# A change to a kernel

A Trainium2 kernel in raw Bass. Each change is traced through the code before it is run; then its result is given, and at the end why.

## The inputs

From the reference program:

~~~python
kernel_name = 'mk_gnn_ffn_d4_gnn_r64_d198d8'
~~~

The reference program's inputs, by name, type and shape:

~~~text
x: float32 [128, 768]
src: int32 [4224]
dst: int32 [4224]
edge_weight: float32 [4224]
L0_gnn_W1: float32 [768, 6144]
L0_gnn_a_src1: float32 [8, 768]
L0_gnn_a_dst1: float32 [8, 768]
L0_gnn_b1: float32 [6144]
L0_gnn_W2: float32 [6144, 768]
L0_gnn_a_src2: float32 [1, 768]
L0_gnn_a_dst2: float32 [1, 768]
L0_gnn_b2: float32 [768]
L0_ffn_v_w: float32 [768]
L0_ffn_v_b: float32 []
L0_ffn_gate_w: float32 [768, 8]
L0_ffn_gate_b: float32 [8]
L0_ffn_w1: float32 [8, 768, 48]
L0_ffn_b1: float32 [8, 48]
L0_ffn_w2: float32 [8, 48, 768]
L0_ffn_b2: float32 [8, 768]
L0_ffn_out_w: float32 [2, 768]
L0_ffn_out_b: float32 [768]
L0_ffn_bk_scale: float32 [768]
L1_gnn_W: float32 [768, 768]
L1_gnn_b: float32 [768]
L1_ffn_Wg: float32 [768, 4]
L1_ffn_bg: float32 [4]
L1_ffn_Wge: float32 [4, 768, 8]
L1_ffn_bge: float32 [4, 8]
L1_ffn_W1: float32 [32, 768, 48]
L1_ffn_b1: float32 [32, 48]
L1_ffn_W2: float32 [32, 48, 768]
L1_ffn_b2: float32 [32, 768]
L2_gnn_Wd: float32 [768, 24]
L2_gnn_bd: float32 [24]
L2_gnn_Wu: float32 [24, 768]
L2_gnn_bu: float32 [768]
L2_gnn_W1: float32 [768, 256]
L2_gnn_b1: float32 [256]
L2_gnn_W2: float32 [256, 768]
L2_gnn_b2: float32 [768]
L2_ffn_w_in: float32 [64, 768]
L2_ffn_g_in: float32 [768]
L2_ffn_w_out: float32 [768, 32]
L2_ffn_g_out: float32 [32]
L3_gnn_W1: float32 [768, 768]
L3_gnn_b1: float32 [768]
L3_gnn_W2: float32 [768, 768]
L3_gnn_b2: float32 [768]
L3_ffn_wq: float32 [768, 768]
L3_ffn_bq: float32 [768]
L3_ffn_wk: float32 [768, 768]
L3_ffn_bk: float32 [768]
L3_ffn_wv: float32 [768, 768]
L3_ffn_bv: float32 [768]
L3_ffn_wo: float32 [768, 768]
L3_ffn_bo: float32 [768]
L3_ffn_ln1_g: float32 [768]
L3_ffn_ln1_b: float32 [768]
L3_ffn_ln2_g: float32 [768]
L3_ffn_ln2_b: float32 [768]
L3_ffn_fc1_w: float32 [48, 768]
L3_ffn_fc1_b: float32 [48]
L3_ffn_fc2_w: float32 [768, 48]
L3_ffn_fc2_b: float32 [768]
L3_ffn_r_ln_g: float32 [768]
L3_ffn_r_ln_b: float32 [768]
L3_ffn_r_in_w: float32 [512, 768]
L3_ffn_r_in_b: float32 [512]
L3_ffn_r_o1_w: float32 [512, 1024]
L3_ffn_r_o1_b: float32 [512]
L3_ffn_r_o2_w: float32 [256, 512]
L3_ffn_r_o2_b: float32 [256]
L3_ffn_r_o3_w: float32 [4, 256]
L3_ffn_r_o3_b: float32 [4]
L3_ffn_lra_down: float32 [3, 256, 768]
L3_ffn_lra_up: float32 [3, 768, 256]
~~~

## The kernel

This version passes the check below. Parts that the changes do not touch are left out, as marked.

~~~python
import concourse.bass as bass
from concourse import mybir
from contextlib import ExitStack
F32 = mybir.dt.float32
BF16 = mybir.dt.bfloat16
I32 = mybir.dt.int32
ALU = mybir.AluOpType
ACT = mybir.ActivationFunctionType
AX = mybir.AxisListType
P = 128
D = 768
C = D // P
UNIT = C * D
SLOTS = 8
EDGES = 4224
EC = EDGES // P
HEADS1 = 8
WIN = 512
# ... lines 19 to 26 left out
G1N, E1N = 4, 8
H0 = E0 * F0
H1N = G1N * E1N * F0
DOWN = 24
HID2 = 256
BIT = 32
RHD = 512
AH, AD = 12, 64
# ... lines 35 to 40 stand in the diff
for _name, _n in (("gat_b1", 48), ("bq", 6), ("bk", 6), ("ln1_g", 6), ("ln1_b", 6), ("r_ln_g", 6),
                  ("r_ln_b", 6), ("ln2_g", 6), ("ln2_b", 6), ("r_in_b", 4), ("r_o1_b", 4), ("r_o2_b", 2)):
# ... lines 43 to 47 left out
for _name, _n in (("l0_b1", H0), ("l2_b1", HID2), ("l0_gate", E0 + 1), ("l1_gate", G1N + G1N * E1N),
                  ("g_out", BIT), ("r_o3_b", 4)):
    ROWS[_name] = (_at, _at + _n)
    _at += _n
NROWS = _at
# ... lines 53 to 59 stand in the diff
    [("l2_w1", 0, P, C * HID2), ("l2_w2", 1536, P, 2 * D), ("l2_win", 3072, P, C * 2 * BIT),
     ("l2_wd", 3456, P, C * DOWN), ("l2_wu", 3600, DOWN + 1, D)],
    [("l3_w1", 0, P, UNIT)],
    [("l3_w2", 0, P, UNIT)],
    [("r_in", 0, P, C * RHD), ("r_o2", 3072, P, 4 * RHD // 2), ("r_o3", 4096, P, 8)],
    [("wq", 0, P, UNIT)],
    [("r_o1", 0, P, 8 * RHD), ("fc1", 8 * RHD, P, C * MLP)],
# ... lines 67 to 73 stand in the diff
(U_L0, U_L1, U_L1W1A, U_L1W1B, U_L1W2A, U_L1W2B, U_L2, U_L3A, U_L3B, U_RIN, U_Q, U_RO1, U_K, U_V,
 U_O, U_DOWN, U_UP) = range(len(UNITS))
def build(nc, a, out):
    ctx = ExitStack()
    with ctx:
        def sb(name, shape, dt=F32):
# ... lines 80 to 86 stand in the diff
        xT = sb("xT", [P, C, P])
        g1 = sb("g1", [P, D])
        g2 = sb("g2", [P, D])
        g3 = sb("g3", [P, D])
        g4 = sb("g4", [P, D])
        h1 = sb("h1", [P, 2 * D])
        h2 = sb("h2", [P, 2 * D])
        avec = sb("avec", [P, 2 * D])
        row0 = sb("row0", [P, D])
        row1 = sb("row1", [P, D])
# ... lines 97 to 111 left out
        rstd = sb("rstd", [P, 1])
        mhalf2 = sb("mhalf2", [P, 2])
# ... lines 114 to 120 stand in the diff
        desc = sb("desc", [P, E1N])
        comb = sb("comb", [P, 44])
# ... lines 123 to 126 left out
        zT = sb("zT", [P, P])
        idx = sb("idx", [P, 2, EC], I32)
# ... lines 129 to 131 left out
        ps = ctx.enter_context(nc.psum_tensor("ps", [P, 8 * WIN], F32))
        def bank(n, w=WIN, off=0, rows_=P):
            return ps[0:rows_, n * WIN + off:n * WIN + off + w]
        def head_psum(par):
            return ps[:, 0:D] if par == 0 else ps[:, WIN + 256:WIN + 256 + D]
        def score_ps(at):
            return ps[:, at * P:(at + 1) * P] if at < 10 else ps[:, (at + 2) * P:(at + 3) * P]
# ... lines 139 to 157 stand in the diff
                S[name] = sem(name)
            return S[name]
        for name in ("x_in w1_second_in w1_first0_in w1_first1_in w1_first2_in w1_first3_in w1_first4_in cols_in graph_in small_in avec_in w1_in0 w1_in1 w2_in0 w2_in1 w2_used hprod "
# ... lines 161 to 164 left out
        for n in range(SLOTS):
            s(f"slot{n}_in")
        landed, filled = [], [0] * SLOTS
        for u, parts in enumerate(UNITS):
            slot = (FIRST_SLOT + u) % SLOTS
            filled[slot] += 16 * len(parts)
            landed.append((slot, filled[slot]))
        released = [("l0_weights_used", 1), ("rows_ps", 6), ("hid_mm", 3), ("hid_mm", 5), ("w2a_used", 1),
                    ("rows_ps", 8), ("rows_ps", 10), ("early_ps", 5), ("rows_ps", 14)]
        def unit(u, name, rearr=None, **kw):
# ... lines 175 to 181 stand in the diff
            slot, value = landed[u]
            eng.wait_ge(S[f"slot{slot}_in"], value)
        cell_at = {}
        def cell(name, n=1):
            if name not in cell_at:
                cell_at[name] = sum(w for _, w in cell_at.values()), n
            lo, w = cell_at[name]
            assert w == n and lo + n <= 128
# ... lines 190 to 195 stand in the diff
        lower, upper = slice(0, MLP + 1), slice(64, 64 + MLP + 1)
        woT, wo_mid = h1[:, 512:512 + C * BIT], h1[0:2 * BIT, D:D + EVEN]
# ... lines 198 to 201 left out
        def node_psum(n):
            return bank(6 + n, EVEN, 128 * n)
        def early_T(c):
            return bank((4, 5, 0)[c // 2], P, c % 2 * P)
        def bits_T(n, w=D // 4, off=0):
# ... lines 207 to 212 stand in the diff
        wuT, up_first = attnT[:].rearrange("p a b -> p (a b)")[:, 0:C * (DOWN + 1)], att[0:DOWN + 1].rearrange("p a b -> p (a b)")
        def col(name, i=None, n=1):
            lo, hi = COLS[name]
            return cols[:, lo:hi] if i is None else cols[:, lo + i:lo + i + n]
        def row(name):
            lo, hi = ROWS[name]
            return rows[:, lo:hi]
# ... lines 220 to 227 left out
        def first_chunk(c):
            return f"w1_first{c}_in" if c < C - 1 else "w1_in0"
# ... lines 230 to 233 left out
        def _(sp):
            def load_avec(h):
                wait(sp, "alpha_ready", h)
                sp.dma_start(avec[:], a["gat_a"][bass.ds(h, 1), :].broadcast_to([P, 2 * D])).then_inc(S["avec_in"], 16)
# ... lines 238 to 249 stand in the diff
                load_avec(h)
                load_w2(h - 1, 1 - par)
# ... lines 252 to 267 stand in the diff
            load_w2(6, 0)
            sp.wait_ge(S["hprod"], 7)
# ... lines 270 to 272 left out
            for u in (U_L1, U_L1W1A, U_L1W1B, U_L2, U_L1W2A, U_L1W2B, *range(U_L3A, len(UNITS))):
                if u == U_L1:
                    sp.wait_ge(S["hprod"], 8)
                if u == U_L1W1A:
                    sp.wait_ge(S["w2_used"], 7)
                if u == U_L1W1B:
                    sp.wait_ge(S["hprod"], 9)
                if u == U_L2:
                    sp.wait_ge(s("edges_summed"), 1)
                if u >= SLOTS:
                    sp.wait_ge(s(released[u - SLOTS][0]), released[u - SLOTS][1])
                if u - SLOTS == U_L2:
                    sp.wait_ge(s("w_quantised"), 1)
                load_unit(u)
            for n, (lo, hi) in enumerate(HALVES):
                sp.wait_ge(s("result_ready"), n + 1)
                sp.dma_start(out[:, lo:hi], xb[:, lo:hi]).then_inc(S["out_done"], 16)
            sp.wait_ge(S["out_done"], 32)
        @block.gpsimd
        def _(pool):
            def link(ins):
                chained(pool, "pool_step", ins)
            def inverse_root(k, root=rstd[:], of=var[:], half=mhalf):
                pool.wait_ge(s("var_ready"), k)
                pool.tensor_tensor(root, of, half, ALU.pow).then_inc(s("rstd_ready"), 1)
# ... lines 298 to 307 left out
            pool.tensor_copy(iotab, iotai).then_inc(s("constants"), 1)
            pool.memset(ones[:], 1.0).then_inc(s("constants"), 1)
            pool.memset(zT[:], 1.0).then_inc(s("constants"), 1)
# ... lines 311 to 333 left out
            pool.wait_ge(S["small_in"], SMALL)
# ... lines 335 to 353 left out
            pool.memset(lin[:, E0 + 1:E0 + 7], -BIG).then_inc(s("bk_const"), 1)
# ... lines 355 to 358 left out
            pool.dma_start(g1[0:G1N * E1N, :], a["l1_b2"]).then_inc(s("in_b2"), 16)
# ... lines 360 to 363 left out
            pool.dma_start(g4[0:BIT, :], a["l2_wout"]).then_inc(s("in_wout"), 16)
# ... lines 365 to 370 left out
            pool.wait_ge(s("hid_ready"), 5)
# ... lines 372 to 380 left out
            pool.dma_start(row0[upper, EVEN:D], a["fc2"][:, EVEN:D]).then_inc(s("in_fc2"), 16)
# ... lines 382 to 388 left out
        def _(act):
            def copy(dst, src):
                return nc.scalar.activation(dst, src, ACT.Copy)
            def link(ins):
                chained(act, "act_step", ins)
# ... lines 394 to 405 left out
            def head_rows(h, par):
# ... lines 407 to 410 left out
                copy(h1[:, par * D:(par + 1) * D], head_psum(par)).then_inc(S["h_rows"], 1)
# ... lines 412 to 437 left out
            act.dma_start(row0[:], broadcast_row(a["gat_b2"], D)).then_inc(S["small_in"], 16)
# ... lines 439 to 445 stand in the diff
                step(h, h % 2)
            step(7, 1, last=True)
            act.wait_ge(s("gat2_first"), 1)
            copy(h1[:, 0:WIN], bank(4)).then_inc(s("gat2_rows"), 1)
# ... lines 450 to 459 left out
            act.wait_ge(s("hid_ready"), 1)
            nc.scalar.activation(h1[:, 0:H0], h1[:, 0:H0], ACT.Gelu_apprx_tanh).then_inc(s("gelued"), 1)
            act.wait_ge(s("hid_ps"), 1)
            copy(h1[:, H0:2 * H0], ps[:, 4 * WIN:4 * WIN + H0]).then_inc(s("hidT"), 1)
# ... lines 464 to 473 left out
            nc.scalar.activation(tk[:, 3, 0:G1N], tk[:, 3, 0:G1N], ACT.Exp).then_inc(s("top_exped"), 1)
            def hidden_gelu(g):
                act.wait_ge(s("hid_ready"), g + 2)
                nc.scalar.activation(h1[:, g * H0:(g + 1) * H0], h1[:, g * H0:(g + 1) * H0], ACT.Gelu) \
                    .then_inc(s("gelued"), 1)
            def hidden_T(g):
                act.wait_ge(s("hid_ps"), g + 2)
                copy(h2[:, g * H0:(g + 1) * H0], bank(4 + g % 2, H0)).then_inc(s("hidT"), 1)
# ... lines 482 to 489 left out
            act.wait_ge(s("early_ps"), 1)
# ... lines 491 to 496 left out
            act.wait_ge(s("early_ps"), 2)
# ... lines 498 to 501 left out
            act.wait_ge(s("mlp_ps"), 1)
            copy(fold_row, bank(7, MLP, 0, 2)).then_inc(s("mlp_copied"), 1)
# ... lines 504 to 507 left out
            for lo, hi in ((0, D // 2), (D // 2, D)):
                nc.scalar.activation(xn[:, lo:hi], x[:, lo:hi], ACT.Identity, bias=mv[:, 0:1], scale=-1.0) \
                    .then_inc(s("early_copied"), 1)
            for n, signal in enumerate(("T_outer_ready", "T_inner_ready", "T_outer_ready")):
                act.wait_ge(s("T_ps"), 16 + n)
                nc.scalar.activation(xT[:, 2 * n:2 * n + 2, :], bank((4, 5, 0)[n], 2 * P).rearrange("p (c n) -> p c n", n=P),
                                     ACT.Copy, scale=-1.0).then_inc(s(signal), 1)
            act.wait_ge(s("mlp_ps"), 2)
            copy(fold_rows, bank(1, 2 * MLP, P)).then_inc(s("mlp_copied"), 1)
# ... lines 517 to 520 left out
            nc.scalar.activation(gate, bit_psum(BIT, BIT), ACT.Silu, scale=cell("unit_in")).then_inc(s("gated"), 1)
            act.wait_ge(s("bits_ps"), 4)
            copy(zT[0:2 * BIT, :], bank(5, P, 0, 2 * BIT)).then_inc(s("early_copied"), 1)
            for n in range(2):
                act.wait_ge(s("early_ps"), 4 + n)
                copy(g1[:, n * EVEN:(n + 1) * EVEN], even(2, n)).then_inc(s("early_copied"), 1)
# ... lines 527 to 534 stand in the diff
            affine_T("zhatT_ps", xT[:].rearrange("p c n -> p (c n)"), "r_ln", "xrT")
            act.wait_ge(s("xb_ready"), 4)
            act.wait_ge(s("mlp_ps"), 4)
            for part in (lower, upper):
                copy(row1[part, 0:EVEN], ps[part, 2 * WIN:2 * WIN + EVEN]).then_inc(s("mlp_copied"), 1)
            affine_T("zhatT_ps", g1, "ln1", "xaT")
            for f in range(4):
                act.wait_ge(s("rin_ps"), f + 1)
                nc.scalar.activation(h1[:, f * P:(f + 1) * P], bank(f % 2, P), ACT.Gelu, bias=col("r_in_b", f)) \
                    .then_inc(s("eT_ready"), 1)
            act.wait_ge(s("mean_ps"), 1)
            nc.scalar.activation(mean_rows, bank(0), ACT.Copy, scale=1.0 / BIT).then_inc(s("mean_copied"), 1)
            for f in range(4):
                act.wait_ge(s("ro1_ps"), f + 1)
                nc.scalar.activation(h1[:, 512 + f * P:512 + (f + 1) * P], bank(6 + f % 2, P), ACT.Gelu,
                                     bias=col("r_o1_b", f)).then_inc(s("h1T_ready"), 1)
            for f in range(2):
                act.wait_ge(s("ro2_ps"), f + 1)
                nc.scalar.activation(h1[:, 1024 + f * P:1024 + (f + 1) * P], bank(f % 2, P), ACT.Gelu,
                                     bias=col("r_o2_b", f)).then_inc(s("h2T_ready"), 1)
            for h in range(AH):
# ... lines 556 to 559 left out
                nc.scalar.activation(h1[:, h * P:(h + 1) * P], score_ps(h), ACT.Exp,
                                     bias=cell("s_negmax", AH)[:, h:h + 1], scale=AD ** -0.5,
# ... lines 562 to 565 left out
            for n in (0, 2):
                act.wait_ge(s("oT_ps"), n + 1)
                copy(xT[:, 2 * n:2 * n + 2, :], bank(n, 2 * P).rearrange("p (c n) -> p c n", n=P)) \
                    .then_inc(s("o_outer_ready"), 1)
            nc.scalar.activation(cell("scrap"), mhalf[:], ACT.Gelu)
            for n in (0, 2):
                act.wait_ge(s("T_ps"), 22 + n)
                copy(xT[:, 2 * n:2 * n + 2, :], bank((6, 7, 4)[n], 2 * P).rearrange("p (c n) -> p c n", n=P)) \
                    .then_inc(s("T_outer_ready"), 1)
            act.wait_ge(s("mlp_rows"), 1)
            nc.scalar.activation(fold_rows[:, 0:MLP], fold_rows[:, MLP:2 * MLP], ACT.Gelu).then_inc(s("mlp_copied"), 1)
            act.wait_ge(s("mlp_ps"), 6)
            copy(zT[:], bank(5, P, 2 * P)).then_inc(s("mlp_copied"), 1)
# ... lines 579 to 585 stand in the diff
        def _(dve):
            def link(ins):
                chained(dve, "dve_step", ins)
# ... lines 589 to 613 left out
            def scaled(dst, product, bias):
                return nc.vector.scalar_tensor_tensor(out=dst, in0=product, scalar=rstd[:], in1=bias, op0=ALU.mult,
                                                      op1=ALU.add)
# ... lines 617 to 713 left out
            def weigh_edges(n):
                for at in range(20 * n, min(20 * n + 20, 3 * EC)):
                    e, k = at // 3, at % 3
                    last_ = nc.vector.tensor_scalar(oh_src[:, 1 + k, e, :], iotab, idxb[:, 1, e:e + 1], ewb[:, k, e:e + 1],
                                                    ALU.is_equal, ALU.mult)
                last_.then_inc(s("ew_rows"), 1)
# ... lines 720 to 734 left out
            dve.wait_ge(S["small_in"], SMALL)
# ... lines 736 to 748 left out
            nc.vector.tensor_copy(h1[:, WIN:D], bank(5, D - WIN)).then_inc(S["h_rows"], 1)
            wait(dve, "alpha_ready", 9)
            head_softmax(8, 0)
            def add_residual(k, at, base, worth_each=None):
                for n, (lo, hi) in enumerate(HALVES):
                    dve.wait_ge(s("rows_ps"), 2 * k - 1 + n)
                    part = ps[:, at + lo:at + hi]
# ... lines 756 to 835 left out
            dve.wait_ge(s("gate_ps"), 1)
# ... lines 837 to 844 left out
            def best_two():
                link(nc.vector.max(best, lin[:, 0:E0]))
                nc.vector.tensor_scalar(weight, lin[:, 0:E0], best[:, 0:1], None, ALU.subtract).then_inc(s("top_shifted"), 1)
                nc.vector.tensor_scalar(level, lin[:, E0:E0 + 1], 1.0, -5.0, ALU.min, ALU.max).then_inc(S["dve_step"], 1)
# ... lines 849 to 858 left out
            def expert_inputs():
                dve.wait_ge(s("hid_mm"), 1)
                scaled(h1[:, 0:H0], bank(0, H0), row("l0_b1")).then_inc(s("hid_ready"), 1)
# ... lines 862 to 920 left out
            part_T(4)
# ... lines 922 to 930 stand in the diff
            pick_first(3, lin[:, 0:G1N], 1, G1N)
            pick_second(lin[:, 0:G1N], 1, G1N)
            top_shares(3, comb[:, 32:36], 1, G1N)
            nc.vector.tensor_tensor(grouped(comb[:, 0:NG], G1N, E1N), grouped(comb[:, 0:NG], G1N, E1N),
                                    wide(comb[:, 32:36], G1N, E1N), ALU.mult).then_inc(s("comb_ready"), 1)
            dve.wait_ge(s("comb_ready"), 2)
# ... lines 937 to 943 stand in the diff
                nc.vector.tensor_tensor(v, v, wide(comb[:, E0 * g:E0 * g + E0], E0, F0), ALU.mult) \
# ... lines 945 to 957 left out
            w_in = unit(U_L2, "l2_win")
# ... lines 959 to 1003 left out
            largest, scale, square = cell("act_max"), cell("act_scale"), cell("square")
# ... lines 1005 to 1011 left out
            def integers(dst, tmp, n, parts):
# ... lines 1013 to 1017 left out
                for k, (lo, hi) in enumerate(cuts):
                    dve.wait_ge(S["dve_step"], used["dve_step"] - parts + k + 1)
# ... lines 1020 to 1056 left out
            nc.vector.tensor_scalar(adj_scaled[:], adj1T[:], rstd[:], None, ALU.mult).then_inc(s("adj_scaled"), 1)
            dve.wait_ge(s("early_ps"), 6)
            nc.vector.tensor_scalar(xn[:, 0:EVEN], node_psum(0), 0.0, None, ALU.max).then_inc(s("node_rows"), 1)
# ... lines 1060 to 1082 left out
            biased_T(g2[:], 2 * WIN, col("bq")).then_inc(s("q_ready"), 1)
            dve.wait_ge(s("k_ps"), 1)
            biased_T(g3[:], 4 * WIN, col("bk")).then_inc(s("k_ready"), 1)
            dve.wait_ge(s("ro3_ps"), 1)
            lg, bit, nbit, sel = cell("router_logits", 4), cell("bits", 2), cell("not_bits", 2), cell("selected", 3)
# ... lines 1088 to 1133 left out
            nc.vector.tensor_copy(xT[:, 2:4, :], bank(7, 2 * P).rearrange("p (c n) -> p c n", n=P)) \
# ... lines 1135 to 1137 left out
            link(nc.vector.tensor_scalar(shift, mv[:, 0:1], rstd[:], -1.0, ALU.mult, ALU.mult))
            dve.wait_ge(s("mlp_copied"), 2)
# ... lines 1140 to 1146 stand in the diff
            dve.wait_ge(s("mlp_copied"), 6)
            nc.vector.tensor_scalar(mlp.rearrange("p (a b) -> p a b", b=64)[:, :, 0:MLP],
                                    fold_rows[:, 0:MLP].unsqueeze(1).broadcast_to([P, 2, MLP]), bit[:, 1:2], None, ALU.mult) \
                .then_inc(s("mlp_rows"), 1)
# ... lines 1151 to 1157 stand in the diff
                dve.wait_ge(s("mlp_ps"), 7 + n)
                link(nc.vector.tensor_tensor(xb[:, n * EVEN:(n + 1) * EVEN], even(0, n), xb[:, n * EVEN:(n + 1) * EVEN],
                                             ALU.add))
# ... lines 1161 to 1165 left out
        def _(pe):
# ... lines 1167 to 1199 left out
            def wait_T(k, c):
                if c in (0, 4):
                    pe.wait_ge(s("T_outer_ready"), 2 * k - 1 + c // 4)
                if c == 2:
                    pe.wait_ge(s("T_inner_ready"), k)
            def turn_fc2():
                pe.wait_ge(s("in_fc2"), 32)
                pe.wait_ge(s("mlp_copied"), 2)
                for c in range(C):
                    last_ = tr(bank(7, MLP + 1, c * (MLP + 1)), row0[lower, c * P:(c + 1) * P],
                               ident[0:MLP + 1, 0:MLP + 1])
                last_.then_inc(s("mlp_ps"), 1)
            def product(k, u, name, at, signal, between=None):
                wait_unit(pe, u)
                w = unit(u, name, "p (c n) -> p c n", c=C)
                for lo, hi in HALVES:
                    if between is not None and lo > 0:
                        between()
                    for c in range(C):
                        if lo == 0:
                            wait_T(k, c)
                        last = mm(ps[:, at + lo:at + hi], xT[:, c, :], w[:, c, lo:hi], start=(c == 0), stop=(c == C - 1))
                    last.then_inc(s(signal), 1)
            def head_product(n, par, in_value, after_first=None, halfway=None):
                if n == 1:
                    pe.wait_ge(S["w1_second_in"], 16)
                else:
# ... lines 1227 to 1233 stand in the diff
                    if lo != parts[0][0]:
                        if after_first is not None:
                            after_first()
                        wait(pe, "h_rows", n)
                    for c in range(C):
                        if c == 3 and lo == parts[0][0] and halfway is not None:
                            halfway()
                        if n == 1 and c == 3 and lo == parts[0][0]:
                            pe.wait_ge(S["w1_in1"], in_value)
                        if n == 1 and c == 4 and lo == parts[0][0]:
                            score_row(0, 0)
                        if n == 1 and c == 3 and lo == parts[1][0]:
                            turn_attention(0)
                        last = mm(ps[:, at + lo:at + hi], xT[:, c, :], w[:, c, lo:hi], start=(c == 0), stop=(c == C - 1))
# ... lines 1248 to 1258 left out
            def aggregate_head(h, par):
# ... lines 1260 to 1262 left out
                for c in range(C):
                    last = mm(ps[:, 6 * WIN + c * P:6 * WIN + (c + 1) * P], h1[:, par * D + c * P:par * D + (c + 1) * P],
                              attnT[:, par, :], start=True, stop=True)
                last.then_inc(S["agg_ready"], 1)
            def head_second(n, par, in_value, chunks=range(C)):
# ... lines 1268 to 1274 stand in the diff
                                  w[:, c, lo:hi], start=(n == 0 and c == 0), stop=False)
                return last
# ... lines 1277 to 1286 left out
                aggregate_head(h, par)
                head_second(h - 1, 1 - par, w2_value).then_inc(S["w2_used"], 1)
# ... lines 1289 to 1295 stand in the diff
                for lo, hi in HALVES:
                    last = mm(ps[:, lo:hi], xT[:, c, :], w[:, c, lo:hi], start=(c == 0), stop=(c == C - 1))
            last.then_inc(S["hprod"], 1)
            def count_edges():
                pe.wait_ge(s("onehots"), 2)
                for e in range(EC):
                    last_ = mm(bank(3, P), oh_dst[:, e, :], oh_src[:, 0, e, :], start=(e == 0), stop=(e == EC - 1))
                last_.then_inc(s("counted"), 1)
# ... lines 1304 to 1317 left out
            head_second(6, 0, 64, range(4, C)).then_inc(S["w2_used"], 1)
            pe.wait_ge(s("ew_rows"), 5)
# ... lines 1320 to 1326 stand in the diff
                              start=False, stop=(c == C - 1))
                last.then_inc(s(signal), 1)
# ... lines 1329 to 1337 left out
            for lo, hi in HALVES:
                mm(ps[:, lo:hi], attnT[:, 0, :], h1[:, lo:hi], start=False, stop=True).then_inc(s("rows_ps"), 1)
# ... lines 1340 to 1351 left out
            last.then_inc(s("gate_ps"), 1)
# ... lines 1353 to 1365 left out
            hidden_first(5).then_inc(s("hid_mm"), 1)
# ... lines 1367 to 1397 left out
            w = unit(U_L2, "l2_w1", "p (c n) -> p c n", c=C)
# ... lines 1399 to 1406 left out
            product(3, U_L1, "l1_w", 0, "rows_ps")
            turn_adjacency(1, adj2T)
# ... lines 1409 to 1426 stand in the diff
                if g >= 2:
                    pe.wait_ge(s("hidT"), g)
                for c in range(3):
                    last_ = tr(bank(4 + g % 2, P, c * P), h1[:, g * H0 + c * P:g * H0 + (c + 1) * P], ident)
                last_.then_inc(s("hid_ps"), 1)
            def hidden_out(g, halves=HALVES):
# ... lines 1433 to 1435 left out
                weights = unit(u, name, "p (c n) -> p c n", c=C)
                for lo, hi in halves:
                    for c in range(3):
                        last_ = mm(ps[:, lo:hi], h2[:, g * H0 + c * P:g * H0 + (c + 1) * P],
                                   weights[:, 3 * (g % 2) + c, lo:hi], start=False, stop=(g == 3 and c == 2))
# ... lines 1441 to 1456 stand in the diff
            pe.wait_ge(s("constants"), 4)
            mm(bank(7, 1, P), ones[:], cell("w_abs", 2)[:, 0:1], start=True, stop=True)
# ... lines 1459 to 1461 left out
            turn_hidden(3)
# ... lines 1463 to 1467 left out
            last.then_inc(s("early_ps"), 1)
# ... lines 1469 to 1472 left out
            w = unit(U_L3A, "l3_w1", "p (c n) -> p c n", c=C)
            quarter = D // 4
            for c in range(C):
                for t in range(4):
                    last = mm(ps[t * BIT:(t + 1) * BIT, 3 * WIN:3 * WIN + quarter], woT[:, c * BIT:(c + 1) * BIT],
                              w[:, c, t * quarter:(t + 1) * quarter], start=(c == 0), stop=(c == C - 1),
                              tile_position=(0, t * BIT))
            last.then_inc(s("early_ps"), 1)
# ... lines 1481 to 1493 left out
            mm(bank(0, HID2), zT[0:DOWN + 1, :], up_first, start=False, stop=True).then_inc(s("l2_ps"), 1)
            pe.wait_ge(s("adj_ready"), 2)
            wait_unit(pe, U_RO1)
            def fold_mean(chunks):
                for c in chunks:
                    lo = COLS["ln2_g"][0] + c
                    last_ = mm(bank(7, MLP, 0, 2), cols[:, lo:lo + C + 1:C], fc1w[:, c, :], start=(c == 0), stop=(c == C - 1))
# ... lines 1501 to 1505 left out
            fold_mean(range(3, C)).then_inc(s("mlp_ps"), 1)
# ... lines 1507 to 1529 left out
            mm(bank(1, MLP, P + MLP), bias1[0:MLP, 1:2].broadcast_to([MLP, P]), ident[0:MLP, 0:MLP], start=False,
               stop=True).then_inc(s("mlp_ps"), 1)
# ... lines 1532 to 1538 left out
            def early(n, chunks):
                for c in chunks:
                    if n == 0:
                        wait_T(6, c)
                    last_ = mm(even(2, n), xT[:, c, :], w[:, c, n * EVEN:(n + 1) * EVEN], start=(c == 0), stop=False)
# ... lines 1544 to 1569 left out
            def early_out(n):
                return mm(even(2, n), zT[n * BIT:(n + 1) * BIT, :], wo_mid[n * BIT:(n + 1) * BIT, :], start=False, stop=True,
                          tile_position=(n * BIT, 0))
            pe.wait_ge(s("early_copied"), 5)
            early_out(0).then_inc(s("early_ps"), 2)
            early(1, range(2, C))
            early_out(1).then_inc(s("early_ps"), 1)
            pe.wait_ge(s("adj_scaled"), 1)
            for n in range(2):
                pe.wait_ge(s("early_copied"), 6 + n)
                mm(node_psum(n), adj_scaled[:], g1[:, n * EVEN:(n + 1) * EVEN], start=False, stop=True).then_inc(s("early_ps"), 1)
# ... lines 1581 to 1586 left out
                if c % 2:
                    last.then_inc(s("T_ps"), 1)
# ... lines 1589 to 1600 stand in the diff
            def product_T(weights, first_bank, outs, operand, signal, emptied=None, ready=None):
                chunks = weights.shape[1]
                for o in range(outs):
                    if emptied is not None and o >= 2:
                        pe.wait_ge(s(emptied), o - 1)
                    to = ps[:, first_bank * WIN + o * P:first_bank * WIN + (o + 1) * P]
                    if emptied is not None:
                        to = bank(first_bank + o % 2, P)
                    for c in range(chunks):
                        if o == 0 and ready is not None:
                            ready(c)
                        last_ = mm(to, weights[:, c, o * P:(o + 1) * P], operand(c), start=(c == 0), stop=(c == chunks - 1))
                    if emptied is not None or o == outs - 1:
                        last_.then_inc(s(signal), 1)
# ... lines 1615 to 1620 left out
            join_mlp(range(4, C)).then_inc(s("mlp_ps"), 1)
# ... lines 1622 to 1664 left out
            def turn_probabilities(g):
                pe.wait_ge(s("p_ready"), g + 1)
                for h in range(4):
                    last_ = tr(bank((4, 5, 3)[g], P, h * P), h1[:, (4 * g + h) * P:(4 * g + h + 1) * P], ident)
                last_.then_inc(s("pT_ps"), 1)
# ... lines 1670 to 1686 left out
            def heads_out(c):
                for half in range(2):
                    at = POSITION[2 * c + half]
                    last_ = mm(out_at(c)[half * AD:(half + 1) * AD],
# ... lines 1691 to 1703 left out
            w = unit(U_O, "wo", "p (c n) -> p c n", c=C)
            for lo, hi in HALVES:
                for c in range(C):
# ... lines 1707 to 1710 left out
                    last = mm(ps[:, 4 * WIN + lo:4 * WIN + hi], xT[:, c, :], w[:, c, lo:hi], start=(c == 0), stop=(c == C - 1))
                last.then_inc(s("wo_ps"), 1)
            for c in range(C):
                if c % 4 == 0:
                    pe.wait_ge(s("h_res"), 1 + c // 4)
# ... lines 1716 to 1737 stand in the diff
                   tile_position=(64 * n, 0)).then_inc(s("mlp_ps"), 1)
            for c in range(C):
                name, value = (("rank_lower", 1), ("rank_lower", 1), ("rank_lower", 2), ("rank_upper", 1), ("rank_upper", 2),
                               ("rank_upper", 2))[c]
                pe.wait_ge(s(name), value)
                last = tr(T_at(c), g4[:, c * P:(c + 1) * P], ident)
# ... lines 1744 to 1749 left out
def lay_out(np, i):
    a = {"x": i["x"], "edge_weight": i["edge_weight"].reshape(P, EC)}
    a["src"], a["dst"] = i["src"].reshape(P, EC), i["dst"].reshape(P, EC)
    a["gat_w1"] = i["L0_gnn_W1"].reshape(C, P, HEADS1, D).transpose(2, 1, 0, 3).reshape(HEADS1, P, UNIT)
    a["gat_w2"] = i["L0_gnn_W2"].reshape(HEADS1, C, P, D).transpose(0, 2, 1, 3).reshape(HEADS1, P, UNIT)
# ... lines 1755 to 1809 left out
~~~

## The check

Each version is built for the chip and then run in the instruction-level simulator with its race detector on. The run must end, and the outputs must be finite and agree with the reference within bounds. A version can fail by a data race, a semaphore race, a deadlock, NaN or inf, wrong values, a read of memory that it has not written, or a refusal by the build. The simulator fills memory that was never written with NaN and refuses most reads of bytes that still belong to an earlier tile. The race detector takes semaphore waits and drains, with what follows from them, as order. Queue order serves between TensorE's matmuls and transposes, except in the row-tile case below; on another engine it does not order a compute instruction's write after an earlier compute instruction's read, whatever the distance. It also counts as data races, when nothing orders them, two engines on one PSUM bank and 32-partition quadrant, reads included; two matmuls from different row tiles of one tiling mode into one bank and quadrant; and two Pool instructions in which different Q7 cores both read or both write the same 16 partitions, the cores being counted from each operand's start partition. A wait on an engine's compute instruction covers its earlier compute instructions. Most reads of SBUF or PSUM bytes last written under another tensor's name are refused, padding included.

## Change 1, to the kernel above

~~~diff
--- before.py
+++ after.py
@@ -35,6 +35,12 @@
 MLP = 48
 HALVES = ((0, WIN), (WIN, D))
 EVEN = D // 2
+N36 = G1N + G1N * E1N
+SLOT_AT, RING = [], 0
+for _k in range(SLOTS):
+    SLOT_AT.append(RING)
+    RING += UNIT + {2: C * N36, 7: C * MLP}.get(_k, 0)
+SHARED = {"gatew1": (0, N36), "l1f_w1a": (N36, N36 + D), "down": (MLP, MLP + D)}
 POSITION = [0, 4, 1, 5, 2, 6, 3, 7, 8, 10, 9, 11]
 COLS = {}
 _at = 0
@@ -53,7 +59,7 @@
 UNITS = [
     [("l0_w1", 0, P, C * H0), ("l0_w2", C * H0, P, 3 * D)],
     [("l1_w", 0, P, UNIT)],
-    [("l1f_w1a", 0, P, UNIT)],
+    [("l1f_w1a", 0, P, C * (N36 + D)), ("gatew1", 0, P, C * (N36 + D))],
     [("l1f_w1b", 0, P, UNIT)],
     [("l1f_w2a", 0, P, UNIT)],
     [("l1f_w2b", 0, P, UNIT)],
@@ -67,7 +73,7 @@
     [("wk", 0, P, UNIT)],
     [("wv", 0, P, UNIT)],
     [("wo", 0, P, UNIT)],
-    [("down", 0, P, UNIT)],
+    [("down", 0, P, C * (MLP + D))],
     [("up", 0, P, UNIT)],
 ]
 FIRST_SLOT = 0
@@ -80,7 +86,7 @@
             return ctx.enter_context(nc.sbuf_tensor(name, shape, dt))
         def sem(name):
             return ctx.enter_context(nc.semaphore(name))
-        ring = sb("ring", [P, SLOTS, UNIT])
+        ring = sb("ring", [P, RING])
         x = sb("x", [P, D])
         xb = sb("xb", [P, D])
         xn = sb("xn", [P, D])
@@ -114,7 +120,6 @@
         mhalf = mhalf2[:, 0:1]
         ones = sb("ones", [P, P])
         gatew = sb("gatew", [P, C * (E0 + 1)])
-        gatew1 = sb("gatew1", [P, C * (G1N + G1N * E1N)])
         lin = sb("lin", [P, 40])
         tk = sb("tk", [P, 5, 32])
         tks = sb("tks", [P, 2, 4])
@@ -139,19 +144,21 @@
         def hat_at(c):
             return bank(4 + c // 2, P, c % 2 * P) if c < 5 else bank(7, P)
         ident = shiftm[:, P:2 * P]
-        scratch = ring[:, 4:8, :].rearrange("p s n -> p (s n)").bitcast(BF16)
+        def slot_part(k, lo=0, hi=UNIT, parts=P):
+            return ring[0:parts, SLOT_AT[k] + lo:SLOT_AT[k] + hi]
+        scratch = slot_part(4, 0, 4 * UNIT).bitcast(BF16)
         n1h = EC * P
         oh_dst = scratch[:, 0:n1h].rearrange("p (e n) -> p e n", n=P)
         oh_src = scratch[:, n1h:5 * n1h].rearrange("p (k e n) -> p k e n", k=4, n=P)
         iotab = scratch[:, 5 * n1h:5 * n1h + P]
-        iotai = ring[:, 7, UNIT - P:UNIT].bitcast(I32)
+        iotai = slot_part(7, UNIT - P, UNIT).bitcast(I32)
         state = h2[:, 384:416]
         prod = h2[:, 512:672]
         w_in_q = g2[:, 256:448].bitcast(BF16)
         w_out_q = g3[0:BIT, 256:640].bitcast(BF16)
         bits = h2[:, 0:384].bitcast(BF16)
         bitsT = h2[:, 384:768].bitcast(BF16)
-        SMALL = 16 * 7
+        SMALL = 16 * 6
         S = {}
         def s(name):
             if name not in S:
@@ -175,7 +182,7 @@
             slot = landed[u][0]
             for part, c0, parts, n in UNITS[u]:
                 if part == name:
-                    v = ring[0:parts, slot, c0:c0 + n]
+                    v = slot_part(slot, c0, c0 + n, parts)
                     return v.rearrange(rearr, **kw) if rearr else v
             raise KeyError(name)
         def wait_unit(eng, u):
@@ -190,6 +197,8 @@
             return cells[:, lo:lo + n]
         twice, both_var, both_root = cell("twice"), cell("both_var", 2), cell("both_root", 2)
         fc1w = unit(U_RO1, "fc1", "p (c n) -> p c n", c=C)
+        fc1_down = unit(U_DOWN, "down", "p (c n) -> p c n", c=C)
+        down = fc1_down[:, :, MLP:MLP + D]
         fold_row = tk[0:2].rearrange("p a b -> p (a b)")[:, 0:MLP]
         fold_rows, mlp = att[:, 0, 0:2 * MLP], att[:, 1, :]
         fc2T = h1[:, 0:C * (MLP + 1)]
@@ -207,6 +216,8 @@
             return bank(4 + n, w, off)
         def bit_psum(n, off=0):
             return bank(1, n, off)
+        def rank_psum(n):
+            return bank(2 + n, EVEN, MLP if n == 0 else 0)
         def even(at, n):
             return bank(at + n, EVEN)
         adj_scaled = adj2T
@@ -238,12 +249,12 @@
             def load_w1(h, par):
                 if h >= 2:
                     sp.wait_ge(S["hprod"], h - 1)
-                sp.dma_start(ring[:, par, :], a["gat_w1"][bass.ds(h, 1)].rearrange("o p n -> (o p) n")) \
+                sp.dma_start(slot_part(par), a["gat_w1"][bass.ds(h, 1)].rearrange("o p n -> (o p) n")) \
                     .then_inc(S[f"w1_in{par}"], 16)
             def load_w2(h, par):
                 if h >= 2:
                     sp.wait_ge(S["w2_used"], h - 1)
-                sp.dma_start(ring[:, 2 + par, :], a["gat_w2"][bass.ds(h, 1)].rearrange("o p n -> (o p) n")) \
+                sp.dma_start(slot_part(2 + par), a["gat_w2"][bass.ds(h, 1)].rearrange("o p n -> (o p) n")) \
                     .then_inc(S[f"w2_in{par}"], 16)
             def load_step(h, par):
                 load_w1(h + 1, 1 - par)
@@ -252,16 +263,21 @@
             def load_unit(u):
                 slot = landed[u][0]
                 for name, c0, parts, n in UNITS[u]:
-                    sp.dma_start(ring[0:parts, slot, c0:c0 + n], a[name]).then_inc(S[f"slot{slot}_in"], 16)
+                    to, of = slot_part(slot, c0, c0 + n, parts), a[name]
+                    if name in SHARED:
+                        lo, hi = SHARED[name]
+                        to = to.rearrange("p (c n) -> p c n", c=C)[:, :, lo:hi]
+                        of = of.rearrange("p (c n) -> p c n", c=C)
+                    sp.dma_start(to, of).then_inc(S[f"slot{slot}_in"], 16)
             sp.dma_start(x[:], a["x"]).then_inc(S["x_in"], 16)
             w1_0 = a["gat_w1"][0:1].rearrange("o p n -> (o p) n")
             for c in range(C):
-                sp.dma_start(ring[:, 0, c * D:(c + 1) * D], w1_0[:, c * D:(c + 1) * D]).then_inc(S[first_chunk(c)], 16)
+                sp.dma_start(slot_part(0, c * D, (c + 1) * D), w1_0[:, c * D:(c + 1) * D]).then_inc(S[first_chunk(c)], 16)
             half = UNIT // 2
             w1_1 = a["gat_w1"][1:2].rearrange("o p n -> (o p) n")
-            sp.dma_start(ring[:, 1, 0:half], w1_1[:, 0:half]).then_inc(S["w1_second_in"], 16)
+            sp.dma_start(slot_part(1, 0, half), w1_1[:, 0:half]).then_inc(S["w1_second_in"], 16)
             load_avec(0)
-            sp.dma_start(ring[:, 1, half:UNIT], w1_1[:, half:UNIT]).then_inc(S["w1_in1"], 16)
+            sp.dma_start(slot_part(1, half, UNIT), w1_1[:, half:UNIT]).then_inc(S["w1_in1"], 16)
             for h in range(1, 7):
                 load_step(h, h % 2)
             load_avec(7)
@@ -439,7 +455,6 @@
             act.dma_start(row1[:], broadcast_row(a["l1_b"], D)).then_inc(S["small_in"], 16)
             act.dma_start(rows[:], broadcast_row(a["rows"], NROWS)).then_inc(S["small_in"], 16)
             act.dma_start(gatew[:], a["gatew"]).then_inc(S["small_in"], 16)
-            act.dma_start(gatew1[:], a["gatew1"]).then_inc(S["small_in"], 16)
             act.dma_start(bias1[0:DOWN, 0:1], a["bd"]).then_inc(S["small_in"], 16)
             act.dma_start(bias1[0:MLP, 1:2], a["fc1_b"]).then_inc(S["small_in"], 16)
             for h in range(2, 7):
@@ -527,8 +542,9 @@
             act.wait_ge(s("early_ps"), 7)
             nc.scalar.activation(xn[:, EVEN:D], node_psum(1), ACT.Relu).then_inc(s("early_copied"), 1)
             part_T(7)
+            act.wait_ge(s("early_ps"), 5)
             for c in range(C):
-                nc.scalar.activation(fc1w[:, c, :], fc1w[:, c, :], ACT.Copy, scale=col("ln2_g", c))
+                nc.scalar.activation(fc1_down[:, c, 0:MLP], fc1w[:, c, :], ACT.Copy, scale=col("ln2_g", c))
             act.wait_ge(s("mlp_ps"), 3)
             copy(fc2T, bank(7, C * (MLP + 1))).then_inc(s("mlp_copied"), 1)
             nc.scalar.activation(cell("scrap"), mhalf[:], ACT.Gelu)
@@ -579,7 +595,7 @@
             sel = cell("selected", 3)
             act.wait_ge(s("rank_ps"), 2)
             for k, lo, hi in ((1, EVEN, 512), (2, 512, D)):
-                nc.scalar.activation(g4[:, lo:hi], even(2, 1)[:, lo - EVEN:hi - EVEN], ACT.Copy, scale=sel[:, k:k + 1]) \
+                nc.scalar.activation(g4[:, lo:hi], rank_psum(1)[:, lo - EVEN:hi - EVEN], ACT.Copy, scale=sel[:, k:k + 1]) \
                     .then_inc(s("rank_upper"), 1)
             part_T(9)
         @block.vector
@@ -922,9 +938,9 @@
             whole_adjacency(1, adj2T)
             dve.wait_ge(s("constants"), 6)
             NG = G1N * E1N
-            dve.wait_ge(s("gate_ps"), 2)
+            dve.wait_ge(s("hid_mm"), 2)
             dve.wait_ge(s("rstd_ready"), 4)
-            link(scaled(lin[:, 0:G1N + NG], bank(7, G1N + NG), row("l1_gate")))
+            link(scaled(lin[:, 0:G1N + NG], bank(0, G1N + NG), row("l1_gate")))
             pick_first(2, lin[:, G1N:G1N + NG], G1N, E1N)
             pick_second(lin[:, G1N:G1N + NG], G1N, E1N)
             top_shares(2, comb[:, 0:NG], G1N, E1N)
@@ -937,7 +953,7 @@
             dve.wait_ge(s("in_l1_b1"), 16)
             def hidden_bias(g):
                 dve.wait_ge(s("hid_mm"), g + 2)
-                scaled(h1[:, g * H0:(g + 1) * H0], bank(g, H0), avec[:, g * H0:(g + 1) * H0]).then_inc(s("hid_ready"), 1)
+                scaled(h1[:, g * H0:(g + 1) * H0], bank(g, H0, N36 if g == 0 else 0), avec[:, g * H0:(g + 1) * H0]).then_inc(s("hid_ready"), 1)
             def hidden_scale(g):
                 dve.wait_ge(s("gelued"), g + 2)
                 v = grouped(h1[:, g * H0:(g + 1) * H0], E0, F0)
@@ -1140,7 +1156,7 @@
             link(nc.vector.scalar_tensor_tensor(out=fold_rows[:, MLP:2 * MLP], in0=fold_rows[:, 0:MLP], scalar=shift,
                                                 in1=fold_rows[:, MLP:2 * MLP], op0=ALU.mult, op1=ALU.add))
             dve.wait_ge(s("mlp_ps"), 5)
-            nc.vector.scalar_tensor_tensor(out=fold_rows[:, MLP:2 * MLP], in0=bank(5, MLP), scalar=rstd[:],
+            nc.vector.scalar_tensor_tensor(out=fold_rows[:, MLP:2 * MLP], in0=bank(2, MLP), scalar=rstd[:],
                                            in1=fold_rows[:, MLP:2 * MLP], op0=ALU.mult, op1=ALU.add) \
                 .then_inc(s("mlp_rows"), 1)
             link(nc.vector.tensor_copy(mlp, bit[:, 1:2].broadcast_to([P, P])))
@@ -1151,7 +1167,7 @@
             link(nc.vector.tensor_tensor(xb[:], x[:], g1[:], ALU.add))
             dve.wait_ge(s("rank_ps"), 1)
             for k, lo, hi in ((0, 0, 256), (1, 256, EVEN)):
-                nc.vector.tensor_scalar(g4[:, lo:hi], even(2, 0)[:, lo:hi], sel[:, k:k + 1], None, ALU.mult) \
+                nc.vector.tensor_scalar(g4[:, lo:hi], rank_psum(0)[:, lo:hi], sel[:, k:k + 1], None, ALU.mult) \
                     .then_inc(s("rank_lower"), 1)
             part_T(9)
             for n in range(2):
@@ -1227,7 +1243,7 @@
                     pe.wait_ge(S[f"w1_in{par}"], in_value)
                 if n >= 2:
                     pe.wait_ge(S["h_rows"], n - 1)
-                w = ring[:, par, :].rearrange("p (c n) -> p c n", c=C)
+                w = slot_part(par).rearrange("p (c n) -> p c n", c=C)
                 at = 0 if par == 0 else WIN + 256
                 parts = ((0, WIN), (WIN, D)) if par == 0 else ((256, D), (0, 256))
                 for lo, hi in parts:
@@ -1268,7 +1284,7 @@
                 if 0 in chunks:
                     pe.wait_ge(S[f"w2_in{par}"], in_value)
                     wait(pe, "elu_ready", n + 1)
-                w = ring[:, 2 + par, :].rearrange("p (c n) -> p c n", c=C)
+                w = slot_part(2 + par).rearrange("p (c n) -> p c n", c=C)
                 for c in chunks:
                     for lo, hi in HALVES:
                         last = mm(ps[:, 4 * WIN + lo:4 * WIN + hi], h2[:, par * D + c * P:par * D + (c + 1) * P],
@@ -1289,7 +1305,7 @@
             pe.wait_ge(s("constants"), 1)
             stay_warm(10)
             transpose_rows(xn, "xn_ready", in_halves(1))
-            w = ring[:, 0, :].rearrange("p (c n) -> p c n", c=C)
+            w = slot_part(0).rearrange("p (c n) -> p c n", c=C)
             for c in range(C):
                 wait_T(1, c)
                 pe.wait_ge(S[first_chunk(c)], 16)
@@ -1320,7 +1336,7 @@
             sum_edges(range(0, 6))
             pe.wait_ge(S["w2_in1"], 64)
             wait(pe, "elu_ready", 8)
-            w = ring[:, 3, :].rearrange("p (c n) -> p c n", c=C)
+            w = slot_part(3).rearrange("p (c n) -> p c n", c=C)
             for (lo, hi), signal in zip(HALVES, ("gat2_first", "hprod")):
                 for c in range(C):
                     last = mm(ps[:, 4 * WIN + lo:4 * WIN + hi], h2[:, D + c * P:D + (c + 1) * P], w[:, c, lo:hi],
@@ -1409,18 +1425,15 @@
             warm_until(5, "var_ready", 4)
             stay_warm(1)
             transpose_rows(xn, "xn_ready", in_halves(4))
-            n36 = G1N + G1N * E1N
-            for c in range(C):
-                wait_T(4, c)
-                last = mm(bank(7, n36), xT[:, c, :], gatew1[:, c * n36:(c + 1) * n36], start=(c == 0), stop=(c == C - 1))
-            last.then_inc(s("gate_ps"), 1)
             def hidden(g):
                 u, name = ((U_L1W1A, "l1f_w1a"), (U_L1W1B, "l1f_w1b"))[g // 2]
                 wait_unit(pe, u)
                 weights = unit(u, name, "p (c n) -> p c n", c=C)
-                lo = (g % 2) * H0
+                lo, hi = ((0, N36 + H0), (N36 + H0, N36 + D), (0, H0), (H0, D))[g]
                 for c in range(C):
-                    last_ = mm(bank(g, H0), xT[:, c, :], weights[:, c, lo:lo + H0], start=(c == 0), stop=(c == C - 1))
+                    if g == 0:
+                        wait_T(4, c)
+                    last_ = mm(bank(g, hi - lo), xT[:, c, :], weights[:, c, lo:hi], start=(c == 0), stop=(c == C - 1))
                 last_.then_inc(s("hid_mm"), 1)
             def turn_hidden(g):
                 pe.wait_ge(s("hid_scaled"), g + 2)
@@ -1441,16 +1454,16 @@
                 return last_
             hidden(0)
             hidden(1)
+            hidden(2)
             pe.wait_ge(s("comb_ready"), 2)
             tr(bank(7, P, 0, 32), comb[:, 0:32], ident).then_inc(s("combT_ps"), 1)
-            hidden(2)
+            hidden(3)
             turn_hidden(0)
-            hidden(3)
-            turn_hidden(1)
             pe.wait_ge(s("combT_ready"), 2)
             pe.wait_ge(s("in_b2"), 16)
             for lo, hi in HALVES:
                 mm(ps[:, lo:hi], combT[0:32, :], g1[0:32, lo:hi], start=True, stop=False)
+            turn_hidden(1)
             hidden_out(0)
             turn_hidden(2)
             pe.wait_ge(s("wsum_ready"), 2)
@@ -1589,12 +1602,11 @@
             product(7, U_L3B, "l3_w2", 0, "rows_ps", between=turn_fc2)
             wait_unit(pe, U_DOWN)
             pe.wait_ge(s("mlp_copied"), 3)
-            w = unit(U_DOWN, "down", "p (c n) -> p c n", c=C)
             def join_mlp(chunks):
                 for c in chunks:
                     for n, part in enumerate((lower, upper)):
                         last_ = mm(ps[part, 2 * WIN:2 * WIN + EVEN], fc2T[:, c * (MLP + 1):(c + 1) * (MLP + 1)],
-                                   w[:, c, n * EVEN:(n + 1) * EVEN], start=(c == 0), stop=(c == C - 1),
+                                   down[:, c, n * EVEN:(n + 1) * EVEN], start=(c == 0), stop=(c == C - 1),
                                    tile_position=(0, 64 * n))
                 return last_
             join_mlp(range(0, 4))
@@ -1716,22 +1728,21 @@
                 last = tr(bank((6, 7, 4)[c // 2], P, c % 2 * P), g1[:, c * P:(c + 1) * P], ident)
                 if c % 2:
                     last.then_inc(s("T_ps"), 1)
-            w = unit(U_DOWN, "down", "p (c n) -> p c n", c=C)
             for n in range(2):
                 for c in range(C):
                     if n == 0:
                         wait_T(8, c)
-                    if n == 0 and c == 4:
-                        for k in range(C):
-                            last = mm(bank(5, MLP), xT[:, k, :], fc1w[:, k, :], start=(k == 0), stop=(k == C - 1))
-                        last.then_inc(s("mlp_ps"), 1)
                     if n == 1 and c == 4:
                         pe.wait_ge(s("mlp_rows"), 2)
                         tr(bank(5, P, 2 * P), mlp, ident).then_inc(s("mlp_ps"), 1)
-                    mm(even(2, n), xT[:, c, :], w[:, c, n * EVEN:(n + 1) * EVEN], start=(c == 0), stop=False)
+                    lo, hi = ((0, MLP + EVEN), (MLP + EVEN, MLP + D))[n]
+                    if n == 0 and c == C - 1:
+                        mm(bank(2, MLP), xT[:, c, :], fc1_down[:, c, 0:MLP], start=False, stop=True).then_inc(s("mlp_ps"), 1)
+                        lo = MLP
+                    mm(bank(2 + n, hi - lo, lo % (MLP + EVEN)), xT[:, c, :], fc1_down[:, c, lo:hi], start=(c == 0), stop=False)
             pe.wait_ge(s("mlp_copied"), 7)
             for n, part in enumerate((lower, upper)):
-                mm(even(2, n), zT[part, :], row1[part, 0:EVEN], start=False, stop=True, tile_position=(64 * n, 0)) \
+                mm(rank_psum(n), zT[part, :], row1[part, 0:EVEN], start=False, stop=True, tile_position=(64 * n, 0)) \
                     .then_inc(s("rank_ps"), 1)
             for n, part in enumerate((lower, upper)):
                 mm(even(0, n), zT[part, :], row0[part, n * EVEN:(n + 1) * EVEN], start=True, stop=True,
~~~

### Trace

1. Hunks in order.
- Constants: `N36` = 4 + 32 = 36. `SLOT_AT` and `RING` give slot 2 an extra C*36 = 216 columns and slot 7 an extra C*48 = 288. `SHARED` is new.
- `UNITS`: `l1f_w1a` and `gatew1` share slot 2 in rows of 804 per chunk; `down` spans C*816 of slot 7.
- `ring` becomes flat, and the `gatew1` tensor goes.
- `slot_part` replaces ring indexing, and `SMALL` drops from 7*16 to 6*16.
- `unit` is rewritten; `fc1_down`, `down` and `rank_psum` are new.
- The SP loads use `slot_part`, with strided loads for `SHARED`.
- ACT: one DMA is removed, scaled fc1 goes into `fc1_down`, and it reads `rank_psum(1)`.
- DVE: the gate moves from bank 7 to bank 0, under `hid_mm` 2. `hidden_bias(0)` reads at offset 36, the MLP product moves from bank 5 to bank 2, and `rank_psum(0)` is read.
- PE: the weight views change, the gate loop is merged into `hidden(0)`, and `hidden(2)`, `hidden(3)` and `turn_hidden(1)` are reordered. `join_mlp` uses `down`, and the final product is merged into banks 2 and 3.

2. Layout. `UNIT` = 4608. Starts are 0, 4608, 9216, 14040, 18648, 23256, 27864, 32472, and `RING` = 37368. Does `scratch`, 4*UNIT from slot 4, stay inside? 18648 + 18432 = 37080, the end of slot 7's first 4608 columns. `iotai`, at slot 7 columns 4480 to 4608, also ends there. SBUF growth is 504 - 216 = 288 fp32 columns, 1152 bytes per partition, which is small.

3. Slot 2 load. `to` is [P, 6, 804]; `gatew1` takes 0:36 and `l1f_w1a` 36:804 of each chunk. The removed matmul read `gatew1[:, c * n36:(c + 1) * n36]`, so the source's chunk order matches. The two DMAs write disjoint columns and give 32 on `slot2_in`. `landed` for U_L1W1A is 32 and for U_Q 48. U_Q is loaded only after `("hid_mm", 3)`, so the 32 can come only from the first two DMAs. By the Trainium skill's DMA page, the full count over both DMAs is what says their data has landed, and 32 is the full count. `SMALL` falls by the one removed DMA.

4. Merged gate. `hidden(0)` takes columns (0, 420) into bank 0, 420 <= 512. `hidden(1)` takes (420, 804) into bank 1; `hidden(2)` and `hidden(3)` keep (0, 384) and (384, 768). With H0 = 384, `bank(0, H0, 36)` is the hidden part and `bank(0, 36)` the gate. `hid_mm` goes to 2 on the last c of `hidden(0)`, and DVE waits for 2 before the gate read. No PE write to bank 0 comes between that increment and the combT products, so this merge signals only after its whole bank is written.

5. Reorder. Do the combT products, `mm(ps[:, lo:hi], combT[0:32, :], ...)`, write bank 1 while DVE still reads it in `hidden_bias(1)`? Before, `turn_hidden(1)` came first, and its `hid_scaled` 3 covered that read. Now only `turn_hidden(0)` (`hid_scaled` 2) and `combT_ready` 2 precede. The order of the DVE calls after `hidden_scale`, and the place of the combT copy, are left out. If `hidden_bias(1)` precedes `hidden_scale(0)`, it is covered. This stays open. The same omitted lines decide whether the copy waits for `turn_hidden(1)`.

6. `gate_ps` loses its second increment. The printed wait for 2 becomes `hid_mm` 2, and the remaining printed one asks for 1. `wait_T(4, c)` moves into `hidden(0)`, so the xT reads stay guarded.

7. Slot 7. ACT writes `fc1_down[:, c, 0:MLP]`, and the DMA writes 48:816 of each chunk. The previous contents, `l3_w1`, are last read by the early products. `early_ps` runs 1, 2, 4, 5, 6, 7, with 5 at `early_out(1)`, after `early(1, ...)`. The DMA waits for 5; ACT already waits for 7, so its new wait for 5 adds nothing and costs nothing. PE waits for `slot7_in` 32 through `wait_unit(pe, U_DOWN)` and for `mlp_copied` 3, whose copy follows the scaled writes on ACT. Both writers are covered before the first read.

8. Final product, indices. For n = 0 and c = 0..4: `bank(2, 432)` from fc1_down columns 0:432, start at c = 0. For c = 5 it is split: first `bank(2, MLP)` from 0:48, then `bank(2, 384, 48)` from 48:432. For n = 1: columns 432:816 into `bank(3, 384, 0)`, as 432 % 432 = 0. `rank_psum(0)` is bank 2 at offset 48 and `rank_psum(1)` bank 3 at 0. Values and accumulation agree: one start at c = 0 covers all 432 columns.

9. Final product, order. The c = 5 trip issues:
`mm(bank(2, MLP), xT[:, c, :], fc1_down[:, c, 0:MLP], start=False, stop=True).then_inc(s("mlp_ps"), 1)`
and directly afterwards, with `lo = MLP` and no wait, the matmul into bank 2 columns 48:432. `mlp_ps` is 1 after `fold_mean`, 2 after the bias product, 3 after `turn_fc2`, 4 after `join_mlp`, so this increment makes 5. DVE has `dve.wait_ge(s("mlp_ps"), 5)` and then the `scalar_tensor_tensor` with `in0=bank(2, MLP)`, on all 128 partitions.

Is the second matmul ordered before that read? The wait covers the incrementing matmul and its predecessors only; the 48:432 matmul is issued after it. Is the read ordered before the matmul? PE's next wait on DVE is `mlp_rows` 2 at n = 1, c = 4, well after it. Could DVE have waited earlier on something later from PE? The next printed PE increment is the mlp transpose, which itself waits for `mlp_rows` 2, and that comes after this DVE read. Nothing orders the pair in either direction.

The columns are disjoint, but the bank and all four quadrants are the same. The Trainium skill's PSUM page says that a TensorE write and a VectorE read on one bank and quadrant at once collide even at disjoint columns, and that the guard must be by bank and quadrant. The check counts the unordered pair as a data race.

10. In the code before the change the fc1 product had bank 5 to itself until `tr(bank(5, P, 2 * P), ...)`, which waits for `mlp_rows` 2, so the DVE read was separated there. Merging into bank 2 took that separation away.

11. The remaining places. The closing products into `rank_psum` wait for `mlp_copied` 7, and ACT and DVE read `rank_psum` after `rank_ps` 2 and 1. While DVE reads bank 2 after `rank_ps` 1, PE writes bank 3, a different bank.

12. Weighing. The bank-2 pair of step 9 is unordered on every schedule and rests wholly on printed lines. The bank-1 question of step 5 would come earlier, but depends on omitted lines; if it is a bank race, it has the same letter. A wait cycle around the combT copy is possible but not shown. The forecast is a data race: a PSUM bank conflict between the last `down` matmul of n = 0 and the DVE read of the fc1 product in bank 2.

Verdict before the run: it fails with a data race (chance of passing: 6 in 100).

### Result

The version failed with a data race.

~~~text
PsumBankConflict: PSUM bank conflict (core 0): DVE READ(ps) and the earlier PE WRITE(ps) both use PSUM bank 2, partitions 0-31, and nothing orders them: the earlier instruction is PE instruction #860 and engine DVE is only synchronized with PE instructions through #859.
Prior Instruction I-2603 :  PE Matmult out=[dt.float32@ps_set+1072:[[4096, 128], [1, 384]]] in=[dt.float32@ring_set+36600:[[37368, 128], [1, 384]], dt.float32@xT_set+640:[[768, 128], [1, 128]]] start_tensor_calc=False stop_tensor_calc=False tile_size=(128, 128) tile_position=(0, 0) 
Current Instruction I-1448 : DVE TensorScalarPtr wait:S[mlp_ps]>=5 out=[dt.float32@att_set+48:[[256, 128], [1, 48]]] in=[dt.float32@ps_set+1024:[[4096, 128], [1, 48]], dt.float32@rstd_set:[[1, 128], [1, 1]], dt.float32@att_set+48:[[256, 128], [1, 48]]] op0=AluOpType.mult reverse0=False op1=AluOpType.add reverse1=False apply_transpose=False is_tensor_scalar_addr=False is_scalar_tensor_tensor=True is_tensor_tensor_scan=False negate_second_output=False  update:S[mlp_rows]++1
~~~

## Trying a fix

Step 9 found it: PE #860 writes 384 columns at `ps` 1072 (bank 2, offset 48), while `mlp_ps` 5 covers #859 and DVE reads 48 columns at 1024. The increment must follow bank 2's last write; swapping the two c = 5 matmuls does that without a wait.

~~~diff
--- before.py
+++ after.py
@@ -1738,7 +1738,8 @@
                     lo, hi = ((0, MLP + EVEN), (MLP + EVEN, MLP + D))[n]
                     if n == 0 and c == C - 1:
-                        mm(bank(2, MLP), xT[:, c, :], fc1_down[:, c, 0:MLP], start=False, stop=True).then_inc(s("mlp_ps"), 1)
                         lo = MLP
                     mm(bank(2 + n, hi - lo, lo % (MLP + EVEN)), xT[:, c, :], fc1_down[:, c, lo:hi], start=(c == 0), stop=False)
+                    if n == 0 and c == C - 1:
+                        mm(bank(2, MLP), xT[:, c, :], fc1_down[:, c, 0:MLP], start=False, stop=True).then_inc(s("mlp_ps"), 1)
             pe.wait_ge(s("mlp_copied"), 7)
             for n, part in enumerate((lower, upper)):
~~~

The incrementing matmul is now the last write to bank 2 before the read, and the closing product waits for `mlp_copied` 7, which follows that read through `mlp_rows` and `mlp_ps` 6. Counts, columns and start flags stay the same, and no wait is added, so no new cycle arises. The remaining risk is a later fault that this one hid; the bank-1 question of step 5 lies earlier in the run and likely passed. Chance of passing: 90 in 100.

The patched version stopped with an error in the simulator.

~~~text
RuntimeError: I-2613: start=False matmul into ps outside an open accumulation group in that PSUM bank (none started, already stopped, or the data belongs to another group): missing start=True?
~~~

### A second try, on top of the first

The first race is not reported; its patch fell short because of an accumulation group that the race may have hidden. Counting on from I-2603, with each wait taking a number, I-2613 is likely the closing product into `rank_psum(0)`, `start=False` in bank 2. The last write there before it is now the 48-column matmul with `stop=True`, so the group is already stopped, although columns 48:432 still need the closing product. That product needs `mlp_copied` 7, hence DVE's read of fc1. One group thus cannot be stopped before the read and open after it, and a new start would drop the partial sum. The fc1 product needs a group of its own in another bank. Bank 5 serves: its next printed write, the `mlp` transpose, waits for `mlp_rows` 2. Loads and views stay.

~~~diff
--- before.py
+++ after.py
@@ -1157,5 +1157,5 @@
                                                 in1=fold_rows[:, MLP:2 * MLP], op0=ALU.mult, op1=ALU.add))
             dve.wait_ge(s("mlp_ps"), 5)
-            nc.vector.scalar_tensor_tensor(out=fold_rows[:, MLP:2 * MLP], in0=bank(2, MLP), scalar=rstd[:],
+            nc.vector.scalar_tensor_tensor(out=fold_rows[:, MLP:2 * MLP], in0=bank(5, MLP), scalar=rstd[:],
                                            in1=fold_rows[:, MLP:2 * MLP], op0=ALU.mult, op1=ALU.add) \
                 .then_inc(s("mlp_rows"), 1)
@@ -1736,10 +1736,9 @@
                         pe.wait_ge(s("mlp_rows"), 2)
                         tr(bank(5, P, 2 * P), mlp, ident).then_inc(s("mlp_ps"), 1)
-                    lo, hi = ((0, MLP + EVEN), (MLP + EVEN, MLP + D))[n]
-                    if n == 0 and c == C - 1:
-                        lo = MLP
-                    mm(bank(2 + n, hi - lo, lo % (MLP + EVEN)), xT[:, c, :], fc1_down[:, c, lo:hi], start=(c == 0), stop=False)
-                    if n == 0 and c == C - 1:
-                        mm(bank(2, MLP), xT[:, c, :], fc1_down[:, c, 0:MLP], start=False, stop=True).then_inc(s("mlp_ps"), 1)
+                    if n == 0:
+                        last = mm(bank(5, MLP), xT[:, c, :], fc1_down[:, c, 0:MLP], start=(c == 0), stop=(c == C - 1))
+                        if c == C - 1:
+                            last.then_inc(s("mlp_ps"), 1)
+                    mm(rank_psum(n), xT[:, c, :], down[:, c, n * EVEN:(n + 1) * EVEN], start=(c == 0), stop=False)
             pe.wait_ge(s("mlp_copied"), 7)
             for n, part in enumerate((lower, upper)):
~~~

Bank 5 now holds a complete fc1 group, stopped before `mlp_ps` 5, and banks 2 and 3 stay open until their closing products. The matmul after the increment writes bank 2, which DVE's fc1 read no longer touches. Semaphore counts are unchanged. Bank 5 is written from c = 0; its `wo` columns should have been read by then, since the transposes waited for `h_res` 2. A fault after this point in the run could still show. Chance of passing: 91 in 100.

The patched version passed the check.

The run confirms that the last patch clears both reported faults in the check; it was not run on a chip. It cures them: bank 5 holds a stopped fc1 group. It gives up the merge of fc1 with `down`: six fc1 matmuls stand apart. That the fc1 product "needs a group of its own" is too strong, as a separate bank for the closing product, added on DVE, could also do. The first try's "must follow bank 2's last write" holds only for writes that are not ordered after the read, and the closing product is ordered after it. The `h_res` remark guesses at left-out lines.

## Why change 1 failed

The deciding rule is one engine per bank and 32-partition quadrant at a time, disjoint columns notwithstanding. The check states it, and so does the Trainium skill's PSUM page. The first kernel held the fc1 product in bank 5, where PE's next write waited for DVE.

The second rule is the simulator's, as its message puts it: in this kernel a `start=False` matmul needs an open accumulation group in its bank. The first try's message, with I-2613 counted as the closing product, fits a `stop=True` on some columns that ends the group for the others as well. Change 1 also put a `start=False` matmul, I-2603, right behind the stop, but its run ended with the race and does not show whether that matmul would have been refused. On a chip the stop flag has no observable effect, by that page.

A chip is exposed to the first fault too: that page says such an overlap raises `PSUM_COLLISION` and mostly gives the reader wrong data (not run).

The trace in hindsight. The forecast was right, and step 9 decided it.

Step 8's judgement that the accumulation agrees went too far: it did not ask what `stop=True` on part of bank 2 does to the closing product. The first try brought that out.

Step 5 left open a bank-1 write by the combT products against `hidden_bias(1)`, resting on left-out lines. The patched version leaves that order untouched and passed, so for the check the doubt closes, as does the wait cycle around the combT copy.

To carry over. When two matmul groups are merged into one PSUM bank and the semaphore increment sits on the first part, check that no later matmul into that bank and quadrant follows the increment before the reader is done, even at disjoint columns. For the simulator, check also that, within one bank and quadrant, no `stop=True` on one part comes, with no new start after it, before a `start=False` matmul that still has to add to the other.
